# Routing constants built early in the window buffer, with finer routing pieces and keep-warm matmuls

A Trainium2 kernel in raw Bass, reviewed for correctness before it was run.

## The reference

~~~python
import numpy as np
import jax
import jax.numpy as jnp
def _softmax(x, axis=-1):
    return jax.nn.softmax(x, axis=axis)
def _gelu(x):
    return jax.nn.gelu(x, approximate=True)
def _silu(x):
    return jax.nn.silu(x)
def _sigmoid(x):
    return jax.nn.sigmoid(x)
def _layernorm(x, axis=-1, eps=1e-05):
    m = jnp.mean(x, axis=axis, keepdims=True)
    v = jnp.var(x, axis=axis, keepdims=True)
    return (x - m) / jnp.sqrt(v + eps)
def _scatter_add(tgt, idx, src, axis=0):
    return tgt.at[idx].add(src)
def _segment_sum(src, seg, n):
    return jax.ops.segment_sum(src, seg, n)
kernel_name = 'mk_gnn_ffn_d1_gnn_r32_0bfe18'
def setup_inputs(seed: int=0):
    np.random.seed(seed)
    _w = jnp.asarray
    def _rec_inputs():
        import jax
        import jax.numpy as jnp
        _gk = jax.random.key(seed)
        x = -0.0002117 + 1 * jax.random.normal(jax.random.fold_in(_gk, 1), (3125, 256), jnp.float32)
        src = jax.random.randint(jax.random.fold_in(_gk, 2), (50000,), 0, 3125, jnp.int32)
        dst = jnp.minimum((3125 * jax.random.uniform(jax.random.fold_in(_gk, 3), (50000,)) ** 2.0).astype(jnp.int32), 99999)
        _o = jnp.argsort(dst, stable=True)
        src = src[_o]
        dst = dst[_o]
        edge_weight = jax.random.uniform(jax.random.fold_in(_gk, 12), (50000,), jnp.float32, 0.0, 1)
        return (x, src, dst, edge_weight)
    x, src, dst, edge_weight = _rec_inputs()
    def _L0_gnn_setup():
        import jax, jax.numpy as jnp
        import numpy as np
        N_NODES = 3125
        N_EDGES = 50000
        D_FEAT = 256
        LAYERS = 3
        EPS = 1e-12
        def _spmm(vals, row, col, h, n_nodes):
            msgs = vals[:, None] * h[col]
            return jax.ops.segment_sum(msgs, row, num_segments=n_nodes, indices_are_sorted=True)
        def _l2_normalize(h):
            norm = jnp.sqrt(jnp.sum(h * h, axis=-1, keepdims=True))
            return h / jnp.maximum(norm, EPS)
        key = jax.random.key(seed)
        k1, k2, k3, k4 = jax.random.split(key, 4)
        x = jax.random.normal(k1, (N_NODES, D_FEAT), dtype=jnp.float32)
        vals = jax.random.uniform(k2, (N_EDGES,), dtype=jnp.float32)
        row = jnp.sort(jax.random.randint(k3, (N_EDGES,), 0, N_NODES, dtype=jnp.int32))
        col = jax.random.randint(k4, (N_EDGES,), 0, N_NODES, dtype=jnp.int32)
        return {'x': x, 'vals': vals, 'row': row, 'col': col}
    _L0_gnn_all = _L0_gnn_setup()
    _L0_gnn_in = {k: v for k, v in _L0_gnn_all.items() if k in ()}
    del _L0_gnn_all
    def _L0_ffn_setup():
        import jax, jax.numpy as jnp
        import numpy as np
        B, S, H, F, E, K = (8, 128, 256, 512, 16, 2)
        EPS = 1e-05
        key = jax.random.key(seed)
        ks = jax.random.split(key, 9)
        sc = 0.02
        return {'x': jax.random.normal(ks[0], (B, S, H), dtype=jnp.float32), 'gate_w': jax.random.normal(ks[1], (H, E), dtype=jnp.float32) * sc, 'gate_b': jnp.zeros((E,), dtype=jnp.float32), 'w1': jax.random.normal(ks[2], (E, H, F), dtype=jnp.float32) * sc, 'b1': jnp.zeros((E, F), dtype=jnp.float32), 'w2': jax.random.normal(ks[3], (E, F, H), dtype=jnp.float32) * sc, 'b2': jnp.zeros((E, H), dtype=jnp.float32), 'gamma': jnp.ones((H,), dtype=jnp.float32), 'beta': jnp.zeros((H,), dtype=jnp.float32)}
    _L0_ffn_all = _L0_ffn_setup()
    _L0_ffn_in = {k: v for k, v in _L0_ffn_all.items() if k in ('gate_w', 'gate_b', 'w1', 'b1', 'w2', 'b2', 'gamma', 'beta')}
    del _L0_ffn_all
    return {'x': x, 'src': src, 'dst': dst, 'edge_weight': edge_weight, 'L0_ffn_gate_w': _L0_ffn_in['gate_w'], 'L0_ffn_gate_b': _L0_ffn_in['gate_b'], 'L0_ffn_w1': _L0_ffn_in['w1'], 'L0_ffn_b1': _L0_ffn_in['b1'], 'L0_ffn_w2': _L0_ffn_in['w2'], 'L0_ffn_b2': _L0_ffn_in['b2'], 'L0_ffn_gamma': _L0_ffn_in['gamma'], 'L0_ffn_beta': _L0_ffn_in['beta']}
def reference(x, src, dst, edge_weight, L0_ffn_gate_w, L0_ffn_gate_b, L0_ffn_w1, L0_ffn_b1, L0_ffn_w2, L0_ffn_b2, L0_ffn_gamma, L0_ffn_beta):
    import jax
    import jax.numpy as jnp
    def _L0_gnn_ref(x, vals, row, col):
        import jax, jax.numpy as jnp
        import numpy as np
        N_NODES = 3125
        N_EDGES = 50000
        D_FEAT = 256
        LAYERS = 3
        EPS = 1e-12
        def _spmm(vals, row, col, h, n_nodes):
            msgs = vals[:, None] * h[col]
            return jax.ops.segment_sum(msgs, row, num_segments=n_nodes, indices_are_sorted=True)
        def _l2_normalize(h):
            norm = jnp.sqrt(jnp.sum(h * h, axis=-1, keepdims=True))
            return h / jnp.maximum(norm, EPS)
        n_nodes = x.shape[0]
        h = x
        acc = x
        for _ in range(LAYERS):
            h = _spmm(vals, row, col, h, n_nodes)
            h = _l2_normalize(h)
            acc = acc + h
        return acc / (LAYERS + 1)
    def _L0_ffn_ref(x, gate_w, gate_b, w1, b1, w2, b2, gamma, beta):
        import jax, jax.numpy as jnp
        import numpy as np
        B, S, H, F, E, K = (8, 128, 256, 512, 16, 2)
        EPS = 1e-05
        gate_logits = x @ gate_w + gate_b
        topk_vals, topk_idx = jax.lax.top_k(gate_logits, K)
        topk_w = jax.nn.softmax(topk_vals, axis=-1)
        h = jax.nn.relu(jnp.einsum('bsh,ehf->bsef', x, w1) + b1)
        expert_out = jnp.einsum('bsef,efh->bseh', h, w2) + b2
        sel = jnp.take_along_axis(expert_out, topk_idx[:, :, :, None], axis=2)
        moe = jnp.sum(topk_w[..., None] * sel, axis=2)
        y = x + moe
        mu = jnp.mean(y, axis=-1, keepdims=True)
        var = jnp.var(y, axis=-1, keepdims=True)
        return (y - mu) / jnp.sqrt(var + EPS) * gamma + beta
    x = x + _L0_gnn_ref(_layernorm(x, axis=-1), edge_weight, src, dst)
    x = x + _L0_ffn_ref(_layernorm(x, axis=-1)[None], L0_ffn_gate_w, L0_ffn_gate_b, L0_ffn_w1, L0_ffn_b1, L0_ffn_w2, L0_ffn_b2, L0_ffn_gamma, L0_ffn_beta)[0]
    return x
_drawn_inputs = setup_inputs
def setup_inputs(seed=0):
    import zlib
    import numpy as np
    out = dict(_drawn_inputs(seed))
    spreads = {'L0_ffn_gate_b': (0.0, 0.1),
     'L0_ffn_b1': (0.0, 0.792),
     'L0_ffn_b2': (0.0, 0.1),
     'L0_ffn_gamma': (1.0, 0.2),
     'L0_ffn_beta': (0.0, 0.1)}
    factors = {'edge_weight': 4.436}
    for name, (base, spread) in spreads.items():
        noise = np.random.default_rng([zlib.crc32(name.encode()), seed]).standard_normal(out[name].shape)
        drawn = base * np.exp(spread * noise) if base else spread * noise
        out[name] = jnp.asarray(drawn.astype(out[name].dtype))
    for name, factor in factors.items():
        out[name] = (out[name] * factor).astype(out[name].dtype)
    return out
~~~

## The kernel before

This version passed the check below.

Parts that the change does not touch are left out, as marked.

~~~python
from contextlib import ExitStack
import concourse.bass as bass
from concourse import mybir
F32 = mybir.dt.float32
F32R = mybir.dt.float32r
BF16 = mybir.dt.bfloat16
I32 = mybir.dt.int32
U32 = mybir.dt.uint32
ALU = mybir.AluOpType
ACT = mybir.ActivationFunctionType
AX = mybir.AxisListType
P = 128
MAGIC = 12582912.0
BIG = 1.0e6
class Sizes:
    def __init__(self, n, d, e, experts, f):
        self.N, self.D, self.EDGES, self.E, self.F = n, d, e, experts, f
        self.CH = -(-n // P)
        self.FULL = n // P
        self.REST = n - self.FULL * P
        self.T = -(-e // P)
        self.TG = -(-self.T // P)
# ... lines 23 to 53 left out
def phase_tables(nc, s, x, src, dst, ew, hf, x1, tab):
    with ExitStack() as ctx:
        def sb(name, shape, dt=F32):
            return ctx.enter_context(nc.sbuf_tensor(name, shape, dt))
        def sem(name):
            return ctx.enter_context(nc.semaphore(name))
        TG, ST, M, CW, CH, B = s.TG, s.STEPS, s.M, s.CW, s.CH, s.BATCH
# ... lines 61 to 92 left out
        ps_t = ctx.enter_context(nc.psum_tensor("ps_t", [P, 2, 512], F32))
        ps_e = ctx.enter_context(nc.psum_tensor("ps_e", [P, 6, 512], F32))
# ... lines 95 to 117 left out
        def _(sp):
# ... lines 119 to 127 left out
            full, tail = rows_of(x, s)
            sp.dma_start(hf[:, 0:s.FULL, :], full).then_inc(x_in, 16)
            sp.wait_ge(cleared, 4)
            sp.dma_start(hf[0:s.REST, s.FULL, :], tail).then_inc(x_in, 16)
            sp.dma_start(x1[:, 0:s.FULL, :], full).then_inc(x1_in, 16)
            sp.wait_ge(cleared, 5)
            sp.dma_start(x1[0:s.REST, s.FULL, :], tail).then_inc(x1_in, 16)
            sp.wait_ge(x1_in, 32)
        @block.gpsimd
        def _(pool):
            g = nc.gpsimd
            kw = dict(allow_small_or_imprecise_dtypes=True)
            for t in (dst_i, src_i, val, hf, x1):
                g.memset(t[:, t.shape[1] - 1, :], 0).then_inc(cleared, 1)
            g.iota(tile_id[:], pattern=[[P, TG]], base=0, channel_multiplier=1, **kw).then_inc(iotas, 1)
            g.iota(step_id[:], pattern=[[1, ST]], base=0, channel_multiplier=0, **kw).then_inc(iotas, 1)
            g.memset(ones[:], 1.0).then_inc(iotas, 1)
            g.iota(tab.key_tab[:, 0:M, :], pattern=[[1, M], [0, 2]], base=0, channel_multiplier=0, **kw)
            g.memset(tab.key_tab[:, M:P, :], -2.0)
            g.iota(tab.lo_tab[:], pattern=[[1, s.LO], [0, 2]], base=0, channel_multiplier=0, **kw)
            pool.wait_ge(rstd_ready, 2)
            pool.wait_ge(x_in, 32)
            for c in range(0, CH, 2):
                g.tensor_scalar(hf[:, c, :], hf[:, c, :], rstd[:, c:c + 1], shift[:, c:c + 1], ALU.mult, ALU.add)
# ... lines 152 to 170 left out
        def _(dve):
# ... lines 172 to 186 left out
            for k in range(TG):
                v.tensor_scalar(passed[:, k, :], step_id[:], end_step[:, k:k + 1], None,
                                ALU.is_gt).then_inc(passed_ready, 1)
            link(v.tensor_copy(src_f[:], src_i[:]))
            floor_div(v, link, hi_f[:], src_f[:], s.LO)
# ... lines 192 to 202 left out
            for k in range(TG):
                v.tensor_scalar(onehot_t[:, k, :], tile_of[:], tile_id[:, k:k + 1], None,
                                ALU.is_equal).then_inc(hot_ready, 1)
            link(v.tensor_tensor(win_of[:], step_id[:], tile_of[:], ALU.subtract))
            dve.wait_ge(x_in, 32)
            for c in range(CH):
                v.bn_stats(stats[:, c, :], hf[:, c, :]).then_inc(stats_ready, 1)
            for k in range(2):
                half = slice(k * H2, (k + 1) * H2)
                dve.wait_ge(expanded, 1 + k)
                link(v.scalar_tensor_tensor(rel[:, half], win_of[:, half], -float(M), ps_e[:, k, 0:H2],
                                            ALU.mult, ALU.add))
            v.tensor_scalar(tab.marks[:, 0, :], rel[:], -1.0, float(M), ALU.max, ALU.min).then_inc(key_ready, 1)
            for c in range(CH):
                dve.wait_ge(stats_ready, c + 1)
# ... lines 218 to 259 left out
            expand((3,), 2)
            expand((4,), 4)
            pe.wait_ge(key_ready, 1)
            expand((5,), 0)
            pe.wait_ge(copied, 2)
            expand((6,), 2)
def phase_layers(nc, s, tab, a_dram, hf, x1, moments):
    with ExitStack() as ctx:
        def sb(name, shape, dt=F32):
            return ctx.enter_context(nc.sbuf_tensor(name, shape, dt))
        def sem(name):
            return ctx.enter_context(nc.semaphore(name))
        B, M, CW, NB, LO, WINS = s.BATCH, s.M, s.CW, s.NB, s.LO, s.WINS
        BANKS, PER = 4, s.PER_BANK
        WIDE = PER * LO
        PAIRS = B // 2
        DVE_PAIRS = PAIRS // 2
        BY_ACT = B - 2 * DVE_PAIRS
        ones = sb("ones_c", [P, P])
        ident = sb("ident_c", [P, P])
        third_b = sb("third_b", [P, 2, B])
        none = sb("none", [P, 512], BF16)
        win = sb("win", [P, WINS, (B + 1) * LO])
        tabs = sem("tabs")
        third_read = sem("third_read")
        third_ready = sem("third_ready")
        key_ready = sem("key_hot_ready")
        hot_ready = sem("hot_ready_b")
        multiplied = sem("multiplied")
        windows_out = sem("windows_out")
        padded = sem("padded")
        PARTS = [slice(p, min(p + 32, M)) for p in range(0, M, 32)]
        stored = [sem(f"stored_{n}") for n in range(len(PARTS))]
        CH, D, G, PASSES = s.CH, s.D, s.GROUP, s.PASSES
        SPR = PASSES * CH
        RING = 5
        NBANK = 8
        SHIFT = 20
        X_FROM = 8
        A_AFTER = NB - 12
        LAST = {6: NB - 2, 10: NB - 1}
# ... lines 301 to 323 left out
        LINKS = 5
        with ExitStack() as early:
            lo_hot, key_hot, key_w = [early.enter_context(nc.sbuf_tensor(name, shape, BF16)) for name, shape in (
                ("lo_hot", [P, 2, PAIRS, LO, 2]), ("key_hot", [P, 2, PAIRS, P, 2]), ("key_w", [P, 2, 3, PAIRS, P, 2]))]
            ps_w = early.enter_context(nc.psum_tensor("ps_w", [P, 2, BANKS * 512], F32))
        h_both = sb("h_both", [P, CH, 2, D], F32R)
        ps = ctx.enter_context(nc.psum_tensor("ps_rows", [P, NBANK, 2 * D], F32))
# ... lines 331 to 361 left out
        def _(sp):
            first = s.W * CW
            sp.wait_ge(tabs, 3)
            sp.dma_start(a_dram.rearrange("i (c n) l -> (i c) (n l)", c=CW)[first:s.CH * P, :],
                         zeros[0:s.CH * P - first, :]).then_inc(padded, 16)
            def store(b, i):
                base = sp.value_load(tab.base[0:1, one(b)], min_val=0, max_val=s.W - 1)
                sp.wait_ge(windows_out, b + 1)
                for n, part in enumerate(PARTS):
                    if late(b, 1):
                        sp.wait_ge(stored[n], b * 16)
                    sp.dma_start(a_dram[bass.DynSlice(base, B), part, :].rearrange("i p l -> p i l"),
                                 win[part, i, 0:B * LO].rearrange("p (i l) -> p i l", l=LO)).then_inc(stored[n], 16)
            sp.wait_ge(padded, 16)
            def written(k):
# ... lines 377 to 386 left out
            for b in range(NB - len(LAST)):
                store(b, b % WINS)
                if A_AFTER <= b < A_AFTER + RING:
                    k = b - A_AFTER
                    for done in stored:
                        sp.wait_ge(done, 16 * written(k))
                    load(0, k)
            for j in range(RING, SPR + RING):
                if j < CH:
                    for done in stored:
                        sp.wait_ge(done, 16 * written(j))
                load(0, j)
                if j in LAST:
# ... lines 400 to 405 left out
        @block.gpsimd
        def _(pool):
            g = nc.gpsimd
            g.memset(none[:], 0.0).then_inc(tabs, 1)
            g.memset(zeros[:], 0.0).then_inc(tabs, 1)
            g.memset(win[:, :, B * LO:(B + 1) * LO], 0.0).then_inc(tabs, 1)
            g.memset(ones[:], 1.0).then_inc(tabs, 1)
            pool.wait_ge(tabs, 4)
            g.affine_select(out=ident[:], in_=ones[:], pattern=[[1, P]], compare_op=ALU.is_equal,
                            fill=0.0, base=0, channel_multiplier=-1).then_inc(tabs, 1)
        @block.scalar
        def _(act):
            def third(b, u):
                if late(b, 2):
                    act.wait_ge(multiplied, b - 1)
                    act.wait_ge(third_ready, (b - 1) * BY_ACT)
                nc.scalar.activation(third_b[:, u, :], tab.marks[:, 4, steps(b)], ACT.Copy).then_inc(third_read, 1)
                act.wait_ge(third_read, b + 1)
                act.wait_ge(key_ready, b + 1)
# ... lines 425 to 427 left out
            def empty(b, i):
                if late(b, WINS):
                    for done in stored:
                        act.wait_ge(done, (b - 3) * 16)
                act.wait_ge(multiplied, b + 1)
                for bank in range(BANKS):
                    ins = nc.scalar.activation(win[:, i, bank * WIDE:(bank + 1) * WIDE],
# ... lines 435 to 447 left out
            def h_high_of(layer, c):
                act.wait_ge(scaled, layer * CH + (c + 1))
                a.activation(h_both[:, c, 0, :], hf[:, c, :], ACT.Copy).then_inc(h_high_ready, 1)
            def evacuate(layer, w):
                act.wait_ge(step_done, layer * SPR + CH * (w + 1))
# ... lines 453 to 457 left out
            def square(layer, w):
                for c in chunks(w):
                    act.wait_ge(joined, layer * CH + (c + 1))
                    if c:
                        act.wait_ge(squared, layer * CH + c)
                    a.activation(squares[:], hf[:, c, :], ACT.Square, accum_out=ssq[:, c:c + 1]).then_inc(squared, 1)
            def roots(layer, w):
                act.wait_ge(clamped, layer * PASSES + (w + 1))
# ... lines 466 to 503 left out
        def _(dve):
# ... lines 505 to 508 left out
            def one_hots(b, u):
                if late(b, 2):
                    dve.wait_ge(multiplied, b - 1)
                    dve.wait_ge(third_ready, (b - 1) * BY_ACT)
                v.tensor_tensor(key_hot[:, u, :, :, :], tab.key_tab[:].unsqueeze(1).broadcast_to([P, PAIRS, P, 2]),
                                mark(b, 0, P), ALU.is_equal).then_inc(key_ready, 1)
                v.tensor_tensor(lo_hot[:, u, :, :, :], tab.lo_tab[:].unsqueeze(1).broadcast_to([P, PAIRS, LO, 2]),
                                mark(b, 1, LO), ALU.is_equal).then_inc(hot_ready, 1)
            def weigh(b, u, k):
                n = DVE_PAIRS if k == 2 else PAIRS
# ... lines 519 to 557 left out
            def scale(w):
                for c in chunks(w):
                    v.tensor_scalar(hf[:, c, :], hf[:, c, :], rinv[:, c:c + 1], None, ALU.mult).then_inc(scaled, 1)
            def add_input(cs):
                for c in cs:
                    v.scalar_tensor_tensor(x1[:, c, :], hf[:, c, :], 1.0 / (s.LAYERS + 1), x1[:, c, :],
# ... lines 564 to 620 left out
        def _(pe):
            mm = nc.tensor.matmul
            pe.wait_ge(tabs, 5)
            def multiply(b, i):
                u = i % 2
# ... lines 626 to 647 left out
                if late(b, 1):
                    pe.wait_ge(windows_out, b)
                    ins = mm(ps_w[:, u, bass.DynSlice(places[0], LO)], ident[:, :],
                             win[:, (i - 1) % WINS, bass.DynSlice(slot, LO)],
                             start=False, stop=False, skip_group_check=True)
                ins.then_inc(multiplied, 1)
            batches(pe, multiply)
            def step(layer, w, c, u, first, last):
# ... lines 656 to 669 left out
                ins.then_inc(step_done, 1)
            pe.wait_ge(windows_out, NB)
            with pe.Fori(0, s.LAYERS) as layer:
                for w in range(PASSES):
                    for c in range(RING):
                        step(layer, w, c, c, c == 0, False)
                    with pe.Fori(1, CH // RING - 1) as it:
                        for u in range(RING):
                            step(layer, w, it * RING + u, u, False, False)
                    for u in range(RING):
                        step(layer, w, CH - RING + u, u, False, u == RING - 1)
def phase_route(nc, s, moments, x1, y, gate_w, gate_b, b1, beta, routes, y_dram, x1_dram):
    with ExitStack() as ctx:
        def sb(name, shape, dt=F32):
            return ctx.enter_context(nc.sbuf_tensor(name, shape, dt))
        def sem(name):
            return ctx.enter_context(nc.semaphore(name))
        CH, D, E, MT, F4 = s.CH, s.D, s.E, s.MT, s.F // P
        NS = MT * s.TB // P
        AHEAD = 6
        K2 = 2 * CH
        KD = D // P
        mv = sb("mv_y", [P, CH, 2])
        std = sb("std_y", [P, CH])
        rstd = sb("rstd_y", [P, CH])
        fix = sb("fix_y", [P, CH])
        shift = sb("shift_y", [P, CH])
        ident = sb("ident", [P, P])
        yT = sb("yT", [P, 4, KD, P])
        gw = sb("gw", [P, KD, E])
        gb = sb("gb", [P, E])
        bt = sb("bt", [P, D])
        b1_sb = sb("b1_sb", [E, s.F])
        logits = sb("logits", [P, CH, E])
        top = sb("top", [P, CH, 8])
        top_i = sb("top_i", [P, CH, 8], U32)
        gap = sb("gap", [P, CH])
        ex = sb("ex", [P, CH])
        den = sb("den", [P, CH])
        choice = sb("choice", [P, 2, CH])
        node_id = sb("node_id2", [P, CH])
        absent = sb("absent", [P, CH])
        e_row = sb("e_row", [P, E])
        e_part = sb("e_part", [P, 1])
        t_row = sb("t_row", [P, MT])
        all_ones = sb("all_ones", [P, E * K2])
        ones_b = sb("ones_b", [P, P], BF16)
        below = sb("below", [P, P], BF16)
        chosen = sb("chosen", [P, E, K2])
        running = sb("running", [P, E, K2])
        place = sb("place", [P, E, K2])
        count_f = sb("count_f", [P, E])
        count_b = sb("count_b", [P, E], BF16)
        prior = sb("prior", [P, E])
# ... lines 724 to 729 left out
        expert_hot = sb("expert_hot", [P, MT])
        place_i = sb("place_i", [P, K2], I32)
        hi_i = sb("place_hi_i", [P, K2], I32)
        lo_i = sb("place_lo_i", [P, K2], I32)
        hi_b = sb("place_hi", [P, K2], BF16)
        lo_b = sb("place_lo", [P, K2], BF16)
        chunk_no = sb("chunk_no", [P, 2, CH], BF16)
        lo_tab = sb("lo_tab_s", [P, P, K2], BF16)
        hi_tab = sb("hi_tab_s", [P, NS, K2], BF16)
        lo_hot = sb("lo_hot_s", [P, P, K2], BF16)
        hi_hot = sb("hi_hot_s", [P, NS, K2], BF16)
        hi_no = sb("hi_no_s", [P, 2, NS, K2], BF16)
        slot_part = sb("slot_part", [P, NS])
        slot_chunk = sb("slot_chunk", [P, NS])
        slot_half = sb("slot_half", [P, NS])
        slot_row = sb("slot_row", [P, NS])
        spare_row = sb("spare_row", [P, NS])
        ps_s = ctx.enter_context(nc.psum_tensor("ps_s", [P, 512], F32))
        ps_y = ctx.enter_context(nc.psum_tensor("ps_y", [P, 4, 4, P], F32))
        ps_l = ctx.enter_context(nc.psum_tensor("ps_l", [P, 512], F32))
        ps_c = ctx.enter_context(nc.psum_tensor("ps_c", [P, 512], F32))
        ps_b = ctx.enter_context(nc.psum_tensor("ps_b", [P, 512], F32))
        consts_in = sem("consts_in")
        tabs = sem("tabs_y")
        link_dve = sem("link_y")
        beta_added = sem("beta_added")
        y_stored = sem("y_stored")
        mv_ready = sem("mv_y_ready")
        std_ready = sem("std_y_ready")
        shift_ready = sem("shift_ready")
# ... lines 760 to 778 left out
        def _(sp):
            sp.dma_start(gw[:, :, :], gate_w.rearrange("(k p) e -> p k e", p=P)).then_inc(consts_in, 16)
            sp.dma_start(gb[:, :], gate_b.rearrange("(a e) -> a e", a=1).broadcast_to([P, E])).then_inc(consts_in, 16)
            sp.dma_start(bt[:, :], beta.rearrange("(a e) -> a e", a=1).broadcast_to([P, D])).then_inc(consts_in, 16)
            sp.dma_start(b1_sb[:, :], b1).then_inc(consts_in, 16)
            full, tail = rows_of(y_dram, s)
            G = s.FULL // 4
            for n in range(4):
                sp.wait_ge(y_even, -(-(n + 1) * G // 2))
                sp.wait_ge(y_odd, (n + 1) * G // 2)
                sp.dma_start(full[:, n * G:(n + 1) * G, :], y[:, n * G:(n + 1) * G, :]).then_inc(y_stored, 16)
            sp.wait_ge(y_even, (CH + 1) // 2)
            sp.dma_start(tail, y[0:s.REST, s.FULL, :]).then_inc(y_stored, 16)
            full, tail = rows_of(x1_dram, s)
            sp.wait_ge(beta_added, s.FULL)
            sp.dma_start(full, x1[:, 0:s.FULL, :]).then_inc(y_stored, 16)
            sp.wait_ge(beta_added, CH)
            sp.dma_start(tail, x1[0:s.REST, s.FULL, :]).then_inc(y_stored, 16)
            sp.wait_ge(y_stored, 16 * 7)
        @block.gpsimd
        def _(pool):
            g = nc.gpsimd
            kw = dict(allow_small_or_imprecise_dtypes=True)
            g.memset(all_ones[:], 1.0).then_inc(tabs, 1)
            g.memset(ones_b[:], 1.0).then_inc(tabs, 1)
            pool.wait_ge(tabs, 2)
            g.affine_select(out=ident[:], in_=all_ones[:, 0:P], pattern=[[1, P]], compare_op=ALU.is_equal,
                            fill=0.0, base=0, channel_multiplier=-1).then_inc(tabs, 1)
            g.affine_select(out=below[:], in_=ones_b[:], pattern=[[1, P]], compare_op=ALU.is_gt,
                            fill=0.0, base=0, channel_multiplier=-1).then_inc(tabs, 1)
            g.iota(node_id[:], pattern=[[P, CH]], base=0, channel_multiplier=1, **kw).then_inc(tabs, 1)
            g.iota(e_row[:], pattern=[[1, E]], base=0, channel_multiplier=0, **kw).then_inc(tabs, 1)
            g.iota(e_part[:], pattern=[[0, 1]], base=0, channel_multiplier=1, **kw).then_inc(tabs, 1)
            g.iota(t_row[:], pattern=[[1, MT]], base=0, channel_multiplier=0, **kw).then_inc(tabs, 1)
            g.iota(lo_tab[:], pattern=[[1, P], [0, K2]], base=0, channel_multiplier=0, **kw).then_inc(tabs, 1)
            g.iota(hi_tab[:], pattern=[[1, NS], [0, K2]], base=0, channel_multiplier=0, **kw).then_inc(tabs, 1)
            g.iota(chunk_no[:], pattern=[[CH, 2], [1, CH]], base=1, channel_multiplier=0, **kw).then_inc(tabs, 1)
            g.iota(spare_row[:], pattern=[[P, NS]], base=(2 * CH + 1) * P, channel_multiplier=1, **kw).then_inc(tabs, 1)
            pool.wait_ge(consts_in, 64)
            for c in range(CH):
                pool.wait_ge((y_odd if c % 2 else y_even), c // 2 + 1)
                g.tensor_tensor(x1[:, c, :], x1[:, c, :], bt[:], ALU.add).then_inc(beta_added, 1)
        @block.scalar
        def _(act):
            a = nc.scalar
            act.wait_ge(mv_ready, 1)
            a.activation(std[:], mv[:, :, 1], ACT.Sqrt).then_inc(std_ready, 1)
# ... lines 826 to 831 left out
            for c in range(0, CH + AHEAD, 2):
                if c < CH:
                    a.activation(y[:, c, :], x1[:, c, :], ACT.Identity, bias=shift[:, c:c + 1],
                                 scale=rstd[:, c:c + 1]).then_inc(y_even, 1)
                if c >= AHEAD and c - AHEAD < CH:
                    copy_turned(c - AHEAD)
            act.wait_ge(gap_ready, 1)
            a.activation(ex[:], gap[:], ACT.Exp).then_inc(exp_ready, 1)
            for k in range(2):
                act.wait_ge(hi_hot_ready, k + 1)
                js = slice(k * CH, (k + 1) * CH)
                a.activation(hi_no[:, 1, :, js], hi_hot[:, :, js], ACT.Copy, scale=e_part[:]).then_inc(numbered, 1)
            act.wait_ge(b1_ready, 1)
            a.activation(routes.b1[:].rearrange("p t f -> p f t"),
                         ps_b[:, 0:F4 * MT].rearrange("p (f t) -> p f t", t=MT), ACT.Copy)
        @block.vector
        def _(dve):
# ... lines 849 to 869 left out
            for c in range(1, CH + AHEAD, 2):
                if c < CH:
                    v.tensor_scalar(y[:, c, :], x1[:, c, :], rstd[:, c:c + 1], shift[:, c:c + 1],
                                    ALU.mult, ALU.add).then_inc(y_odd, 1)
                if c >= AHEAD + 1 and c - AHEAD < CH:
                    copy_turned(c - AHEAD)
# ... lines 876 to 880 left out
                v.max(top[:, c, :], logits[:, c, :]).then_inc(topped, 1)
            for c in range(CH):
                dve.wait_ge(topped, c + 1)
                ins = v.max_index(top_i[:, c, :], top[:, c, :], logits[:, c, :])
            link(ins)
            v.tensor_tensor(gap[:], top[:, :, 1], top[:, :, 0], ALU.subtract).then_inc(gap_ready, 1)
            dve.wait_ge(tabs, 12)
            link(v.tensor_scalar(absent[:], node_id[:], float(s.N) - 0.5, 100.0, ALU.is_gt, ALU.mult))
            for k in range(2):
                link(v.tensor_copy(choice[:, k, :], top_i[:, :, k]))
                link(v.tensor_tensor(choice[:, k, :], choice[:, k, :], absent[:], ALU.add))
            flat = choice[:].rearrange("p k c -> p (k c)")
            link(v.tensor_tensor(chosen[:], flat.unsqueeze(1).broadcast_to([P, E, K2]),
# ... lines 894 to 917 left out
            link(v.tensor_scalar(hi_i[:], place_i[:], 7, None, ALU.arith_shift_right))
            link(v.tensor_scalar(lo_i[:], place_i[:], 127, None, ALU.bitwise_and))
            link(v.tensor_copy(hi_b[:], hi_i[:]))
            link(v.tensor_copy(lo_b[:], lo_i[:]))
            link(v.tensor_tensor(hi_b[:].rearrange("p (k c) -> p k c", k=2), hi_b[:].rearrange("p (k c) -> p k c", k=2),
                                 absent[:].unsqueeze(1).broadcast_to([P, 2, CH]), ALU.add))
            for k in range(2):
                js = slice(k * CH, (k + 1) * CH)
                v.tensor_tensor(hi_hot[:, :, js], hi_tab[:, :, js], hi_b[:, js].unsqueeze(1).broadcast_to([P, NS, CH]),
                                ALU.is_equal).then_inc(hi_hot_ready, 1)
                v.tensor_tensor(lo_hot[:, :, js], lo_tab[:, :, js], lo_b[:, js].unsqueeze(1).broadcast_to([P, P, CH]),
                                ALU.is_equal).then_inc(split_ready, 1)
                dve.wait_ge(hi_hot_ready, k + 1)
                v.tensor_tensor(hi_no[:, 0, :, js], hi_hot[:, :, js],
                                chunk_no[:, k, :].unsqueeze(1).broadcast_to([P, NS, CH]),
                                ALU.mult).then_inc(split_ready, 1)
            link(v.tensor_tensor(past[:], t_row[:].unsqueeze(2).broadcast_to([P, MT, E]),
                                 tile_end[:].unsqueeze(1).broadcast_to([P, MT, E]), ALU.is_ge))
            link(v.tensor_reduce(expert_f[:], past[:], AX.X, ALU.add))
            link(v.tensor_scalar(expert_f[:], expert_f[:], float(E - 1), None, ALU.min))
            link(v.tensor_copy(routes.expert[:], expert_f[:]))
            v.tensor_scalar(expert_hot[:], expert_f[:], e_part[:], None, ALU.is_equal).then_inc(hot_ready, 1)
            dve.wait_ge(slots_ready, 1)
            link(v.tensor_copy(slot_part[:], ps_s[:, NS:2 * NS]))
# ... lines 942 to 946 left out
            v.scalar_tensor_tensor(routes.token[:], slot_half[:], float(P), slot_part[:], ALU.mult, ALU.add)
            link(v.scalar_tensor_tensor(spare_row[:], slot_chunk[:], -0.5, spare_row[:], ALU.is_lt, ALU.mult))
            v.tensor_tensor(routes.row[:], slot_row[:], spare_row[:], ALU.add)
        @block.tensor
        def _(pe):
            t = nc.tensor
            pe.wait_ge(tabs, 4)
            pe.wait_ge(consts_in, 64)
            def gate(c):
                pe.wait_ge((turned_odd if c % 2 else turned_even), c // 2 + 1)
                for k in range(KD):
                    ins = t.matmul(ps_l[:, c * E:(c + 1) * E], yT[:, c % 4, k, :], gw[:, k, :],
                                   start=(k == 0), stop=(k == KD - 1))
                ins.then_inc(gated, 1)
            for c in range(CH):
                pe.wait_ge((y_odd if c % 2 else y_even), c // 2 + 1)
                if c >= 4:
                    pe.wait_ge((turned_odd if c % 2 else turned_even), (c - 4) // 2 + 1)
                for k in range(KD):
                    ins = t.transpose(ps_y[:, c % 4, k, :], y[:, c, k * P:(k + 1) * P], ident[:, :])
                ins.then_inc(turned, 1)
                if c >= 2:
                    gate(c - 2)
            gate(CH - 2)
            gate(CH - 1)
            pe.wait_ge(counts, 1)
            t.matmul(ps_c[:, 0:E], ones_b[:, :], count_b[:, :], start=True, stop=True)
            t.matmul(ps_c[:, E:2 * E], below[:, :], count_b[:, :], start=True, stop=True).then_inc(counted, 1)
            for j in range(K2):
                if j % CH == 0:
                    pe.wait_ge(split_ready, 2 * (j // CH + 1))
                    pe.wait_ge(numbered, j // CH + 1)
                ins = t.matmul(ps_s[:, 0:2 * NS], lo_hot[:, :, j], hi_no[:, :, :, j].rearrange("p a b -> p (a b)"),
                               start=(j == 0), stop=(j == K2 - 1))
            ins.then_inc(slots_ready, 1)
            pe.wait_ge(hot_ready, 1)
            for f in range(F4):
                ins = t.matmul(ps_b[:, f * MT:(f + 1) * MT], b1_sb[:, f * P:(f + 1) * P], expert_hot[0:E, :],
                               start=True, stop=True)
            ins.then_inc(b1_ready, 1)
class Routes:
    def __init__(self, nc, ctx, s):
        def sb(name, shape, dt=F32):
            return ctx.enter_context(nc.sbuf_tensor(name, shape, dt))
        self.weight = sb("r_weight", [P, 2, s.CH])
        self.token = sb("r_token", [P, s.MT * s.TB // P], U32)
        self.row = sb("r_row", [P, s.MT * s.TB // P], U32)
        self.expert = sb("r_expert", [P, s.MT], I32)
        self.b1 = sb("r_b1", [P, s.MT, s.F // P])
def phase_experts(nc, s, routes, w1, w2, b2, y_dram, moe_dram):
    with ExitStack() as ctx:
        def sb(name, shape, dt=F32):
            return ctx.enter_context(nc.sbuf_tensor(name, shape, dt))
        def sem(name):
            return ctx.enter_context(nc.semaphore(name))
        D, F, MT, TB = s.D, s.F, s.MT, s.TB
        KD, KF, HALVES = D // P, F // P, TB // P
        WN = KD * F
# ... lines 1005 to 1018 left out
        ps_x = ctx.enter_context(nc.psum_tensor("ps_x", [P, 2, KD, TB], F32))
        ps_h = ctx.enter_context(nc.psum_tensor("ps_h", [P, 2, KF, TB], F32))
        ps_o = ctx.enter_context(nc.psum_tensor("ps_o", [P, 2, HALVES, D], F32))
# ... lines 1022 to 1058 left out
        def experts_of(engine, t, n):
# ... lines 1060 to 1062 left out
            return values
        def of_expert(tile, e):
            return tile[:, bass.DynSlice(e, 1), :].rearrange("p a n -> p (a n)")
        @block.sync
# ... lines 1067 to 1077 left out
        @block.gpsimd
        def _(pool):
            g = nc.gpsimd
            g.memset(ones[:], 1.0).then_inc(tabs, 1)
            pool.wait_ge(tabs, 1)
            g.affine_select(out=ident[:], in_=ones[:], pattern=[[1, P]], compare_op=ALU.is_equal,
                            fill=0.0, base=0, channel_multiplier=-1).then_inc(tabs, 1)
            def gather(t):
                if t >= 2:
                    pool.wait_ge(x_turned, t - 1)
                for h in range(HALVES):
                    g.indirect_dma_start(
# ... lines 1090 to 1093 left out
            def scatter(t):
                pool.wait_ge(y_ready, (t + 1) * HALVES)
                for h in range(HALVES):
                    g.indirect_dma_start(
# ... lines 1098 to 1106 left out
            for u in range(2):
                pool.wait_ge(y_stored[u], 16 * HALVES * (MT // 2))
        @block.scalar
        def _(act):
# ... lines 1111 to 1132 left out
            def load_b2(t, u, e):
                if late(t, 2):
                    act.wait_ge(y_ready, (t - 1) * HALVES)
                act.dma_start(b2_t[:, u, :], b2[bass.DynSlice(e, 1), :].broadcast_to([P, D])).then_inc(b2_loaded[u], 16)
            def run(t, u):
                if there(t):
# ... lines 1139 to 1195 left out
        def _(pe):
# ... lines 1197 to 1235 left out
            def run(t, u):
# ... lines 1237 to 1240 left out
                if there(t - 1):
                    second(t - 1, 1 - u)
            pe.wait_ge(tabs, 2)
            turn(0, 0)
            iterations(pe, MT - 2, run)
            for t in (MT - 1, MT):
                run(t, t % 2)
def phase_combine(nc, s, routes, gamma, x1_dram, y_dram, moe_dram, out):
    with ExitStack() as ctx:
        def sb(name, shape, dt=F32):
            return ctx.enter_context(nc.sbuf_tensor(name, shape, dt))
        def sem(name):
            return ctx.enter_context(nc.semaphore(name))
        CH, D = s.CH, s.D
        cuts = [0, 2, 6, 11, 16, 20, 23, CH]
        GROUPS = [range(a, b) for a, b in zip(cuts, cuts[1:])]
        NG = len(GROUPS)
# ... lines 1258 to 1285 left out
        def _(sp):
            sp.dma_start(gm[:, :], gamma.rearrange("(a e) -> a e", a=1).broadcast_to([P, D])).then_inc(gm_in, 16)
            def load(dram, tile, into, g):
                full, tail = rows_of(dram, s)
                cs = slice(GROUPS[g].start, min(GROUPS[g].stop, s.FULL))
                sp.dma_start(tile[:, cs, :], full[:, cs, :]).then_inc(into, 16)
                if g == NG - 1:
                    sp.dma_start(tile[0:s.REST, s.FULL, :], tail).then_inc(into, 16)
            for g in range(NG):
                load(y_dram, y, y_in[g], g)
# ... lines 1296 to 1300 left out
            for c in range(CH):
                sp.wait_ge(done, c + 1)
                sp.dma_start(out[c * P:c * P + rows(c), :], y[0:rows(c), c, :]).then_inc(stored, 16)
            sp.wait_ge(stored, 16 * CH)
        @block.scalar
        def _(act):
# ... lines 1307 to 1318 left out
        def _(dve):
# ... lines 1320 to 1328 left out
            def finish(g):
# ... lines 1330 to 1334 left out
                for c in GROUPS[g]:
                    n = rows(c)
                    dve.wait_ge(scaled, c + 1)
                    v.tensor_tensor(y[0:n, c, :], y[0:n, c, :], x1[0:n, c, :], ALU.add).then_inc(done, 1)
            n_mixed = 0
            for g in range(NG):
# ... lines 1341 to 1352 left out
                for c in cs:
                    dve.wait_ge(mixed, n_mixed - G + (c - cs.start) + 1)
                    v.bn_stats(stats[0:rows(c), c, :], y[0:rows(c), c, :]).then_inc(stats_ready, 1)
                for c in cs:
# ... lines 1357 to 1369 left out
class Tables:
    def __init__(self, nc, ctx, s):
        def sb(name, shape, dt=F32):
            return ctx.enter_context(nc.sbuf_tensor(name, shape, dt))
# ... lines 1374 to 1378 left out
def program(nc, x, src, dst, edge_weight, gate_w, gate_b, w1, b1, w2, b2, gamma, beta, out):
    s = Sizes(x.shape[0], x.shape[1], src.shape[0], gate_w.shape[1], w1.shape[2])
    a_dram = nc.dram_tensor("a_rows", [s.WALL, s.M, s.LO], F32, kind="Internal").ap()
    y_dram = nc.dram_tensor("tokens", [s.N, s.D], F32, kind="Internal").ap()
    x1_dram = nc.dram_tensor("x1_beta", [s.N, s.D], F32, kind="Internal").ap()
    moe_dram = nc.dram_tensor("results", [2 * s.CH * P + s.MT * s.TB, s.D], F32, kind="Internal").ap()
    with ExitStack() as ctx:
        routes = Routes(nc, ctx, s)
        with ExitStack() as nodes:
            x1, hf = [nodes.enter_context(nc.sbuf_tensor(name, [P, s.CH, s.D], F32))
                      for name in ("x1", "hf")]
            moments = nodes.enter_context(nc.sbuf_tensor("moments", [P, s.CH, 6], F32))
            with ExitStack() as stairs:
                tab = Tables(nc, stairs, s)
                phase_tables(nc, s, x, src, dst, edge_weight, hf, x1, tab)
                phase_layers(nc, s, tab, a_dram, hf, x1, moments)
            y = hf
            phase_route(nc, s, moments, x1, y, gate_w, gate_b, b1, beta, routes, y_dram, x1_dram)
        phase_experts(nc, s, routes, w1, w2, b2, y_dram, moe_dram)
        phase_combine(nc, s, routes, gamma, x1_dram, y_dram, moe_dram, out)
NAMES = ["x", "src", "dst", "edge_weight", "L0_ffn_gate_w", "L0_ffn_gate_b", "L0_ffn_w1", "L0_ffn_b1",
         "L0_ffn_w2", "L0_ffn_b2", "L0_ffn_gamma", "L0_ffn_beta"]
def kernel(**inputs):
    import numpy as np
# ... lines 1403 to 1406 left out
    for name in NAMES:
        a = np.ascontiguousarray(inputs[name])
        arrays["in_" + name] = a
        aps.append(nc.dram_tensor("in_" + name, a.shape, mybir.dt.from_np(a.dtype), kind="ExternalInput").ap())
    out = nc.dram_tensor("out", inputs["x"].shape, F32, kind="ExternalOutput").ap()
# ... lines 1412 to 1415 left out
~~~

## The change

The routing phase used to begin by having GpSimd build its identity, triangular mask, iotas and comparison tables. These are now built during the graph layers, in the space of the window buffer `win`, once the last window has been stored and multiplied; `win` is moved to an outer scope so that the contents survive into routing. The one-hot work of routing is cut from two halves into four pieces so that VectorE, ScalarE and TensorE overlap sooner. Dummy matmuls on zeros keep TensorE busy across its waits, and the beta addition starts only after every token row has been normalised.

~~~diff
--- before.py
+++ after.py
@@ -262,9 +262,9 @@
             pe.wait_ge(key_ready, 1)
             expand((5,), 0)
             pe.wait_ge(copied, 2)
             expand((6,), 2)
-def phase_layers(nc, s, tab, a_dram, hf, x1, moments):
+def phase_layers(nc, s, tab, a_dram, hf, x1, moments, win, consts):
     with ExitStack() as ctx:
         def sb(name, shape, dt=F32):
             return ctx.enter_context(nc.sbuf_tensor(name, shape, dt))
         def sem(name):
@@ -278,17 +278,17 @@
         ones = sb("ones_c", [P, P])
         ident = sb("ident_c", [P, P])
         third_b = sb("third_b", [P, 2, B])
         none = sb("none", [P, 512], BF16)
-        win = sb("win", [P, WINS, (B + 1) * LO])
         tabs = sem("tabs")
         third_read = sem("third_read")
         third_ready = sem("third_ready")
         key_ready = sem("key_hot_ready")
         hot_ready = sem("hot_ready_b")
         multiplied = sem("multiplied")
         windows_out = sem("windows_out")
         padded = sem("padded")
+        const_ready = sem("const_ready")
         PARTS = [slice(p, min(p + 32, M)) for p in range(0, M, 32)]
         stored = [sem(f"stored_{n}") for n in range(len(PARTS))]
         CH, D, G, PASSES = s.CH, s.D, s.GROUP, s.PASSES
         SPR = PASSES * CH
@@ -412,8 +412,30 @@
             g.memset(ones[:], 1.0).then_inc(tabs, 1)
             pool.wait_ge(tabs, 4)
             g.affine_select(out=ident[:], in_=ones[:], pattern=[[1, P]], compare_op=ALU.is_equal,
                             fill=0.0, base=0, channel_multiplier=-1).then_inc(tabs, 1)
+            kw = dict(allow_small_or_imprecise_dtypes=True)
+            for done in stored:
+                pool.wait_ge(done, 16 * NB)
+            pool.wait_ge(multiplied, NB)
+            E, MT, K2 = s.E, s.MT, 2 * s.CH
+            NS = MT * s.TB // P
+            g.memset(consts.all_ones, 1.0).then_inc(const_ready, 1)
+            g.memset(consts.ones_b, 1.0).then_inc(const_ready, 1)
+            g.memset(consts.none, 0.0)
+            pool.wait_ge(const_ready, 2)
+            g.affine_select(out=consts.ident, in_=consts.all_ones[:, 0:P], pattern=[[1, P]], compare_op=ALU.is_equal,
+                            fill=0.0, base=0, channel_multiplier=-1)
+            g.affine_select(out=consts.below, in_=consts.ones_b, pattern=[[1, P]], compare_op=ALU.is_gt,
+                            fill=0.0, base=0, channel_multiplier=-1)
+            g.iota(consts.node_id, pattern=[[P, CH]], base=0, channel_multiplier=1, **kw)
+            g.iota(consts.e_row, pattern=[[1, E]], base=0, channel_multiplier=0, **kw)
+            g.iota(consts.e_part, pattern=[[0, 1]], base=0, channel_multiplier=1, **kw)
+            g.iota(consts.t_row, pattern=[[1, MT]], base=0, channel_multiplier=0, **kw)
+            g.iota(consts.lo_tab, pattern=[[1, P], [0, K2]], base=0, channel_multiplier=0, **kw)
+            g.iota(consts.hi_tab, pattern=[[1, NS], [0, K2]], base=0, channel_multiplier=0, **kw)
+            g.iota(consts.chunk_no, pattern=[[CH, 2], [1, CH]], base=1, channel_multiplier=0, **kw)
+            g.iota(consts.spare_row, pattern=[[P, NS]], base=(2 * CH + 1) * P, channel_multiplier=1, **kw)
         @block.scalar
         def _(act):
             def third(b, u):
                 if late(b, 2):
@@ -677,9 +699,9 @@
                         for u in range(RING):
                             step(layer, w, it * RING + u, u, False, False)
                     for u in range(RING):
                         step(layer, w, CH - RING + u, u, False, u == RING - 1)
-def phase_route(nc, s, moments, x1, y, gate_w, gate_b, b1, beta, routes, y_dram, x1_dram):
+def phase_route(nc, s, consts, moments, x1, y, gate_w, gate_b, b1, beta, routes, y_dram, x1_dram):
     with ExitStack() as ctx:
         def sb(name, shape, dt=F32):
             return ctx.enter_context(nc.sbuf_tensor(name, shape, dt))
         def sem(name):
@@ -688,14 +710,18 @@
         NS = MT * s.TB // P
         AHEAD = 6
         K2 = 2 * CH
         KD = D // P
+        ident, none, ones_b, below = consts.ident, consts.none, consts.ones_b, consts.below
+        all_ones, node_id, e_row, e_part = consts.all_ones, consts.node_id, consts.e_row, consts.e_part
+        t_row, spare_row, chunk_no = consts.t_row, consts.spare_row, consts.chunk_no
+        lo_tab, hi_tab = consts.lo_tab, consts.hi_tab
+        PIECES = [(k, slice(a, b)) for k in range(2) for a, b in ((0, CH // 2), (CH // 2, CH))]
         mv = sb("mv_y", [P, CH, 2])
         std = sb("std_y", [P, CH])
         rstd = sb("rstd_y", [P, CH])
         fix = sb("fix_y", [P, CH])
         shift = sb("shift_y", [P, CH])
-        ident = sb("ident", [P, P])
         yT = sb("yT", [P, 4, KD, P])
         gw = sb("gw", [P, KD, E])
         gb = sb("gb", [P, E])
         bt = sb("bt", [P, D])
@@ -706,16 +732,9 @@
         gap = sb("gap", [P, CH])
         ex = sb("ex", [P, CH])
         den = sb("den", [P, CH])
         choice = sb("choice", [P, 2, CH])
-        node_id = sb("node_id2", [P, CH])
         absent = sb("absent", [P, CH])
-        e_row = sb("e_row", [P, E])
-        e_part = sb("e_part", [P, 1])
-        t_row = sb("t_row", [P, MT])
-        all_ones = sb("all_ones", [P, E * K2])
-        ones_b = sb("ones_b", [P, P], BF16)
-        below = sb("below", [P, P], BF16)
         chosen = sb("chosen", [P, E, K2])
         running = sb("running", [P, E, K2])
         place = sb("place", [P, E, K2])
         count_f = sb("count_f", [P, E])
@@ -732,26 +751,21 @@
         hi_i = sb("place_hi_i", [P, K2], I32)
         lo_i = sb("place_lo_i", [P, K2], I32)
         hi_b = sb("place_hi", [P, K2], BF16)
         lo_b = sb("place_lo", [P, K2], BF16)
-        chunk_no = sb("chunk_no", [P, 2, CH], BF16)
-        lo_tab = sb("lo_tab_s", [P, P, K2], BF16)
-        hi_tab = sb("hi_tab_s", [P, NS, K2], BF16)
         lo_hot = sb("lo_hot_s", [P, P, K2], BF16)
         hi_hot = sb("hi_hot_s", [P, NS, K2], BF16)
         hi_no = sb("hi_no_s", [P, 2, NS, K2], BF16)
         slot_part = sb("slot_part", [P, NS])
         slot_chunk = sb("slot_chunk", [P, NS])
         slot_half = sb("slot_half", [P, NS])
         slot_row = sb("slot_row", [P, NS])
-        spare_row = sb("spare_row", [P, NS])
         ps_s = ctx.enter_context(nc.psum_tensor("ps_s", [P, 512], F32))
         ps_y = ctx.enter_context(nc.psum_tensor("ps_y", [P, 4, 4, P], F32))
         ps_l = ctx.enter_context(nc.psum_tensor("ps_l", [P, 512], F32))
         ps_c = ctx.enter_context(nc.psum_tensor("ps_c", [P, 512], F32))
         ps_b = ctx.enter_context(nc.psum_tensor("ps_b", [P, 512], F32))
         consts_in = sem("consts_in")
-        tabs = sem("tabs_y")
         link_dve = sem("link_y")
         beta_added = sem("beta_added")
         y_stored = sem("y_stored")
         mv_ready = sem("mv_y_ready")
@@ -797,27 +811,12 @@
             sp.wait_ge(y_stored, 16 * 7)
         @block.gpsimd
         def _(pool):
             g = nc.gpsimd
-            kw = dict(allow_small_or_imprecise_dtypes=True)
-            g.memset(all_ones[:], 1.0).then_inc(tabs, 1)
-            g.memset(ones_b[:], 1.0).then_inc(tabs, 1)
-            pool.wait_ge(tabs, 2)
-            g.affine_select(out=ident[:], in_=all_ones[:, 0:P], pattern=[[1, P]], compare_op=ALU.is_equal,
-                            fill=0.0, base=0, channel_multiplier=-1).then_inc(tabs, 1)
-            g.affine_select(out=below[:], in_=ones_b[:], pattern=[[1, P]], compare_op=ALU.is_gt,
-                            fill=0.0, base=0, channel_multiplier=-1).then_inc(tabs, 1)
-            g.iota(node_id[:], pattern=[[P, CH]], base=0, channel_multiplier=1, **kw).then_inc(tabs, 1)
-            g.iota(e_row[:], pattern=[[1, E]], base=0, channel_multiplier=0, **kw).then_inc(tabs, 1)
-            g.iota(e_part[:], pattern=[[0, 1]], base=0, channel_multiplier=1, **kw).then_inc(tabs, 1)
-            g.iota(t_row[:], pattern=[[1, MT]], base=0, channel_multiplier=0, **kw).then_inc(tabs, 1)
-            g.iota(lo_tab[:], pattern=[[1, P], [0, K2]], base=0, channel_multiplier=0, **kw).then_inc(tabs, 1)
-            g.iota(hi_tab[:], pattern=[[1, NS], [0, K2]], base=0, channel_multiplier=0, **kw).then_inc(tabs, 1)
-            g.iota(chunk_no[:], pattern=[[CH, 2], [1, CH]], base=1, channel_multiplier=0, **kw).then_inc(tabs, 1)
-            g.iota(spare_row[:], pattern=[[P, NS]], base=(2 * CH + 1) * P, channel_multiplier=1, **kw).then_inc(tabs, 1)
             pool.wait_ge(consts_in, 64)
+            pool.wait_ge(y_odd, CH // 2)
+            pool.wait_ge(y_even, (CH + 1) // 2)
             for c in range(CH):
-                pool.wait_ge((y_odd if c % 2 else y_even), c // 2 + 1)
                 g.tensor_tensor(x1[:, c, :], x1[:, c, :], bt[:], ALU.add).then_inc(beta_added, 1)
         @block.scalar
         def _(act):
             a = nc.scalar
@@ -836,11 +835,11 @@
                 if c >= AHEAD and c - AHEAD < CH:
                     copy_turned(c - AHEAD)
             act.wait_ge(gap_ready, 1)
             a.activation(ex[:], gap[:], ACT.Exp).then_inc(exp_ready, 1)
-            for k in range(2):
-                act.wait_ge(hi_hot_ready, k + 1)
-                js = slice(k * CH, (k + 1) * CH)
+            for n, (k, cs) in enumerate(PIECES):
+                act.wait_ge(hi_hot_ready, n + 1)
+                js = slice(k * CH + cs.start, k * CH + cs.stop)
                 a.activation(hi_no[:, 1, :, js], hi_hot[:, :, js], ACT.Copy, scale=e_part[:]).then_inc(numbered, 1)
             act.wait_ge(b1_ready, 1)
             a.activation(routes.b1[:].rearrange("p t f -> p f t"),
                          ps_b[:, 0:F4 * MT].rearrange("p (f t) -> p f t", t=MT), ACT.Copy)
@@ -883,9 +882,8 @@
                 dve.wait_ge(topped, c + 1)
                 ins = v.max_index(top_i[:, c, :], top[:, c, :], logits[:, c, :])
             link(ins)
             v.tensor_tensor(gap[:], top[:, :, 1], top[:, :, 0], ALU.subtract).then_inc(gap_ready, 1)
-            dve.wait_ge(tabs, 12)
             link(v.tensor_scalar(absent[:], node_id[:], float(s.N) - 0.5, 100.0, ALU.is_gt, ALU.mult))
             for k in range(2):
                 link(v.tensor_copy(choice[:, k, :], top_i[:, :, k]))
                 link(v.tensor_tensor(choice[:, k, :], choice[:, k, :], absent[:], ALU.add))
@@ -920,17 +918,18 @@
             link(v.tensor_copy(hi_b[:], hi_i[:]))
             link(v.tensor_copy(lo_b[:], lo_i[:]))
             link(v.tensor_tensor(hi_b[:].rearrange("p (k c) -> p k c", k=2), hi_b[:].rearrange("p (k c) -> p k c", k=2),
                                  absent[:].unsqueeze(1).broadcast_to([P, 2, CH]), ALU.add))
-            for k in range(2):
-                js = slice(k * CH, (k + 1) * CH)
-                v.tensor_tensor(hi_hot[:, :, js], hi_tab[:, :, js], hi_b[:, js].unsqueeze(1).broadcast_to([P, NS, CH]),
+            for n, (k, cs) in enumerate(PIECES):
+                js = slice(k * CH + cs.start, k * CH + cs.stop)
+                C = cs.stop - cs.start
+                v.tensor_tensor(hi_hot[:, :, js], hi_tab[:, :, js], hi_b[:, js].unsqueeze(1).broadcast_to([P, NS, C]),
                                 ALU.is_equal).then_inc(hi_hot_ready, 1)
-                v.tensor_tensor(lo_hot[:, :, js], lo_tab[:, :, js], lo_b[:, js].unsqueeze(1).broadcast_to([P, P, CH]),
+                v.tensor_tensor(lo_hot[:, :, js], lo_tab[:, :, js], lo_b[:, js].unsqueeze(1).broadcast_to([P, P, C]),
                                 ALU.is_equal).then_inc(split_ready, 1)
-                dve.wait_ge(hi_hot_ready, k + 1)
+                dve.wait_ge(hi_hot_ready, n + 1)
                 v.tensor_tensor(hi_no[:, 0, :, js], hi_hot[:, :, js],
-                                chunk_no[:, k, :].unsqueeze(1).broadcast_to([P, NS, CH]),
+                                chunk_no[:, k, cs].unsqueeze(1).broadcast_to([P, NS, C]),
                                 ALU.mult).then_inc(split_ready, 1)
             link(v.tensor_tensor(past[:], t_row[:].unsqueeze(2).broadcast_to([P, MT, E]),
                                  tile_end[:].unsqueeze(1).broadcast_to([P, MT, E]), ALU.is_ge))
             link(v.tensor_reduce(expert_f[:], past[:], AX.X, ALU.add))
@@ -949,9 +948,12 @@
             v.tensor_tensor(routes.row[:], slot_row[:], spare_row[:], ALU.add)
         @block.tensor
         def _(pe):
             t = nc.tensor
-            pe.wait_ge(tabs, 4)
+            def idle(n):
+                for _ in range(n):
+                    t.matmul(ps_b[:, :], none[:, 0:P], none[:, :], start=True, stop=True)
+            idle(14)
             pe.wait_ge(consts_in, 64)
             def gate(c):
                 pe.wait_ge((turned_odd if c % 2 else turned_even), c // 2 + 1)
                 for k in range(KD):
@@ -968,23 +970,50 @@
                 if c >= 2:
                     gate(c - 2)
             gate(CH - 2)
             gate(CH - 1)
+            idle(42)
             pe.wait_ge(counts, 1)
             t.matmul(ps_c[:, 0:E], ones_b[:, :], count_b[:, :], start=True, stop=True)
             t.matmul(ps_c[:, E:2 * E], below[:, :], count_b[:, :], start=True, stop=True).then_inc(counted, 1)
-            for j in range(K2):
-                if j % CH == 0:
-                    pe.wait_ge(split_ready, 2 * (j // CH + 1))
-                    pe.wait_ge(numbered, j // CH + 1)
-                ins = t.matmul(ps_s[:, 0:2 * NS], lo_hot[:, :, j], hi_no[:, :, :, j].rearrange("p a b -> p (a b)"),
-                               start=(j == 0), stop=(j == K2 - 1))
+            idle(28)
+            for n, (k, cs) in enumerate(PIECES):
+                pe.wait_ge(split_ready, 2 * (n + 1))
+                pe.wait_ge(numbered, n + 1)
+                for j in range(k * CH + cs.start, k * CH + cs.stop):
+                    ins = t.matmul(ps_s[:, 0:2 * NS], lo_hot[:, :, j], hi_no[:, :, :, j].rearrange("p a b -> p (a b)"),
+                                   start=(j == 0), stop=(j == K2 - 1))
             ins.then_inc(slots_ready, 1)
             pe.wait_ge(hot_ready, 1)
             for f in range(F4):
                 ins = t.matmul(ps_b[:, f * MT:(f + 1) * MT], b1_sb[:, f * P:(f + 1) * P], expert_hot[0:E, :],
                                start=True, stop=True)
             ins.then_inc(b1_ready, 1)
+class RouteConstants:
+    def __init__(self, s, win):
+        words = win[:].rearrange("p i n -> p (i n)")
+        at = [0]
+        def take(n, dt):
+            per = 2 if dt == BF16 else 1
+            used = -(-n // per)
+            tile = words[:, at[0]:at[0] + used]
+            at[0] += used
+            return tile.bitcast(BF16)[:, 0:n] if dt == BF16 else tile
+        E, K2, MT = s.E, 2 * s.CH, s.MT
+        NS = MT * s.TB // P
+        self.all_ones = take(E * K2, F32)
+        self.ident = take(P, F32)
+        self.node_id = take(s.CH, F32)
+        self.e_row = take(E, F32)
+        self.e_part = take(1, F32)
+        self.t_row = take(MT, F32)
+        self.spare_row = take(NS, F32)
+        self.ones_b = take(P, BF16)
+        self.below = take(P, BF16)
+        self.none = take(512, BF16)
+        self.chunk_no = take(K2, BF16).rearrange("p (k c) -> p k c", k=2)
+        self.lo_tab = take(P * K2, BF16).rearrange("p (l j) -> p l j", j=K2)
+        self.hi_tab = take(NS * K2, BF16).rearrange("p (l j) -> p l j", j=K2)
 class Routes:
     def __init__(self, nc, ctx, s):
         def sb(name, shape, dt=F32):
             return ctx.enter_context(nc.sbuf_tensor(name, shape, dt))
@@ -1387,14 +1416,16 @@
         with ExitStack() as nodes:
             x1, hf = [nodes.enter_context(nc.sbuf_tensor(name, [P, s.CH, s.D], F32))
                       for name in ("x1", "hf")]
             moments = nodes.enter_context(nc.sbuf_tensor("moments", [P, s.CH, 6], F32))
+            win = nodes.enter_context(nc.sbuf_tensor("win", [P, s.WINS, (s.BATCH + 1) * s.LO], F32))
+            consts = RouteConstants(s, win)
             with ExitStack() as stairs:
                 tab = Tables(nc, stairs, s)
                 phase_tables(nc, s, x, src, dst, edge_weight, hf, x1, tab)
-                phase_layers(nc, s, tab, a_dram, hf, x1, moments)
+                phase_layers(nc, s, tab, a_dram, hf, x1, moments, win, consts)
             y = hf
-            phase_route(nc, s, moments, x1, y, gate_w, gate_b, b1, beta, routes, y_dram, x1_dram)
+            phase_route(nc, s, consts, moments, x1, y, gate_w, gate_b, b1, beta, routes, y_dram, x1_dram)
         phase_experts(nc, s, routes, w1, w2, b2, y_dram, moe_dram)
         phase_combine(nc, s, routes, gamma, x1_dram, y_dram, moe_dram, out)
 NAMES = ["x", "src", "dst", "edge_weight", "L0_ffn_gate_w", "L0_ffn_gate_b", "L0_ffn_w1", "L0_ffn_b1",
          "L0_ffn_w2", "L0_ffn_b2", "L0_ffn_gamma", "L0_ffn_beta"]
~~~

## The check

The check is the build for the chip, then a run in the instruction-level simulator with its race detector on. The run must end, and the outputs must be finite and agree with the reference within bounds. The ways it can end:

A. it passes
B. a data race: two accesses to the same memory (SBUF, PSUM or DRAM) that nothing orders, a PSUM bank conflict among them
C. a semaphore race: a wait that different increments can meet, or an increment or clear that is not ordered with a wait and can change what the wait sees
D. deadlock or hang: instructions wait on each other for ever, whether the build finds the cycle, the simulator stops, or the run times out
E. NaN or inf turns up in an output or on the way
F. wrong values: finite, but they differ from the reference by more than the check allows
G. a read of memory that was never written or still holds another tile's data, or an access out of bounds
H. the build refuses the kernel: no space, an operand or instruction that the hardware rules do not allow, or a check of the builder such as low-precision accumulation
I. the chip stops the program with an error

## The review, before the run

**Overlay of constants on `win` (highest risk).**
- ScalarE writes `win`. The store DMAs read it, and TensorE reads the previous window through `win[:, (i - 1) % WINS, ...]`.
- GpSimd now overwrites it after `pool.wait_ge(done, 16 * NB)` on every part and `pool.wait_ge(multiplied, NB)`.
- Each `store` adds 16 to each `stored[n]`. NB − 2 stores come from the first loop and two from `LAST`, so 16·NB is the final total and is reached only when every read has landed.
- `multiplied` rises once per batch, so NB covers the last carry read and the reads of the zero pad.
- ScalarE's writes, including partitions above M, are ordered through `windows_out`, SP, the DMA and `stored`.
- SP and TensorE need only the first five `tabs` increments from GpSimd, which precede the new waits. No cycle arises.
- The six hidden lines that begin in the `LAST` branch are an unseen link.

**Within GpSimd.** `ident` and `below` read `all_ones` and `ones_b` after `const_ready` reaches 2. No other new instruction reads a constant. The early pad memset of `win` was already waited for through `tabs`.

**Across phases.** The constants carry no final semaphore, and the `tabs_y` waits are gone. The passing version already depends on the block end in this way: `routes.row` and `routes.b1` are written last without an increment and used in the next phase.

**Space and layout.**
- CH = 25, K2 = 50, E = 16. With TB = 256 and MT about 40, NS is about 80.
- Words taken: 800 + 128 + 25 + 16 + 1 + 40 + 80 + 64 + 64 + 256 + 25 + 3200 + 2000, about 6,700.
- `ps_e[:, k, 0:H2]` bounds the steps near 1,024, which suggests LO = 128 and B = 16. The wait `(b - 3) * 16` suggests WINS = 4. `win` then has 4·17·128 = 8,704 words, so the constants fit.
- Every view starts on a 4-byte word. The bf16 counts are even, so `bitcast(BF16)[:, 0:n]` loses nothing.
- `win` now also occupies about 34 KiB during `phase_tables`. With `x1` and `hf` (50 KiB) and several tables of 4 to 16 KiB, an estimate of roughly 175 KiB stays under the usable 208 KiB. Some of those tensors are hidden. Layers holds the same total as before, and routing swaps about 27 KiB of private tables for `win`.

**Idle matmuls.**
- `none` is zeroed in the preceding phase. They write only `ps_b`, 512 fp32 columns, exactly one bank, with start and stop set.
- `ps_s`, `ps_y`, `ps_l`, `ps_c` and `ps_b` use 1 + 4 + 1 + 1 + 1 = 8 banks, so no other engine touches that bank meanwhile.
- The real `ps_b` matmuls follow in TensorE order with `start=True`. ScalarE reads only after `b1_ready`, and no idle matmul follows.

**Four pieces.**
- `PIECES` covers columns 0–12, 12–25, 25–37 and 37–50.
- `hi_hot_ready` reaches 4, `numbered` 4 and `split_ready` 8. The waits n + 1, n + 1 and 2(n + 1) match.
- The matmuls still visit j = 0..49 in order with one start and one stop.
- TensorE reads column j while later columns are being written. These are disjoint elements, and the passing version already interleaved its halves the same way, including the odd bf16 boundary at column 25.
- Broadcast shapes use C = 12 or 13, matching `chunk_no[:, k, cs]`.

**Beta.** GpSimd waits for `y_odd` 12 and `y_even` 13, exactly the totals. No producer of `y` depends on `beta_added`. All reads of `x1` for `y` finish before it changes, and the stores still wait for `beta_added`.

**Numerics.** Values and dtypes of the constants are unchanged. The bf16 iotas stay at or below 127, so they are exact. `spare_row` is altered once, as before.

Least trust: the `win` overlay, namely the hidden last stores, the longer lifetime's SBUF cost in `phase_tables`, and the width-changing `bitcast`. None yields a concrete failure.

A 0.85, B 0.04, C 0.01, D 0.01, E 0.01, F 0.02, G 0.01, H 0.04, I 0.01

Forecast: A.

## The result

The version passed the check. It also gave the right result on a Trainium2 chip.

## Which parts matter

Each of these was run through the same check:

- the change without its part at lines 753 to 887 (from `tabs = sem("tabs_y")`) of the kernel before: failed with a data race ("RaceCondition: Single-core race (core 0) / READ(win) without proper synchronization with prior op WRITE(win) which is Pool instruction #50, but this READ is only synchronized with Pool instructions through #47. / Prior Instruction I-11450 :  PL TensorScalarAffineSelect wait:S[tabs_y]>=2 out=[dt.float32@win_set+800:[[8320, 128], [1, 128]]] in=[R[Pool_zero], dt.float32@win_set:[[8320, 128], [1, 128]]] base=0 pattern=[[1, 128]] channel_multiplier=-1 compare_op=AluOpType.is_equal fill_value=nan  update:S[tabs_y]++1")

## Why

The riskiest step is giving the memory of `win` a second owner. Three orderings have to hold.

**Old owner against new writer.** GpSimd starts overwriting only after `for done in stored: pool.wait_ge(done, 16 * NB)` and `pool.wait_ge(multiplied, NB)`.
- Each `store` adds 16 to every `stored[n]`, once per batch. The final total therefore means that every store DMA has finished reading `win`.
- ScalarE's window writes come before those DMAs through `sp.wait_ge(windows_out, b + 1)`.
- TensorE reads the previous window for the carry and increments `multiplied` once per batch, so NB covers the last such read.

The `multiplied` wait orders the carry read directly. That order also appears to follow from the full `stored` total, because `empty` runs `act.wait_ge(multiplied, b + 1)` before ScalarE writes the window that `windows_out` releases to the store. Waiting for a smaller `stored` total would leave DMA reads open. Neither wait was changed in a run.

**New writer against the routing readers.** Most of the moved instructions carry no increment, and routing no longer has `tabs`. The order comes from the end of the layers block.

The failed run supports this. It restored the routing-phase builders, which now write into `win`, while TensorE's old `pe.wait_ge(tabs, 4)` stayed replaced by `idle(14)`. The detector named the write at `win_set+800`. That is word 800, where `take` puts `ident` after the E·K2 = 16·50 words of `all_ones`.

The write is "Pool instruction #50", and the read is synchronised "only" through #47. In code order the two memsets come just before that `affine_select`, so #48 and #49 fit them. Everything earlier on GpSimd was then already ordered with the reader.

The message does not name the reader. The only printed routing read of `ident` is TensorE's transpose. In the full change GpSimd does not write these constants during routing, so that unordered pair is gone.

**Within GpSimd.** `pool.wait_ge(const_ready, 2)` puts both memsets before the two `affine_select` instructions that read them.

**Counts.** `PIECES` has four entries. `hi_hot_ready` and `numbered` reach 4 and `split_ready` reaches 8, which match the waits `n + 1`, `n + 1` and `2 * (n + 1)`.

The failed run also restored ScalarE's two-trip loop, whose two `numbered` increments could not meet TensorE's later waits for 3 and 4. The race was reported first, so that stall was not seen.

**Space.** The tool text gives `win` 8320 words per partition. The constants take 4579 + MT + 26·NS words. With the estimates MT = 40 and NS = 80 that is 6699. The build also accepted the longer life of `win`.

**Dummy matmuls.** They write all 512 columns of `ps_b`, one bank. They precede the real bias matmuls in TensorE order, and those begin with `start=True`. ScalarE reads the bank only after `b1_ready`.

**Beta.** The waits for `CH // 2` = 12 and `(CH + 1) // 2` = 13 are the exact totals, and no producer of `y` waits on `beta_added`.

**Not settled.** The last two stores lie in left-out lines. No run removes the overlay waits, the four-piece split or the dummy matmuls one at a time, and no timing is shown.

## On a chip

This version also gave the right result on a Trainium2 chip, so correctness was not left to the simulator alone. Whether the dummy matmuls keep TensorE's clock up is open: the Trainium skill's page "TensorE: Matmul & The Clock Gate" says the clock follows recent activity in a free-running window, and no timing is shown for this kernel.

## The review in hindsight

The forecast was right. The deciding step was the ordering across phases: the constants "carry no final semaphore", and the review accepted this because the passing version already relies on the block end for `routes.row` and `routes.b1`. The failed run bears that out, since its read was ordered with GpSimd work up to #47 and not with the routing-phase builder at #50.

One estimate was wrong. The review took "LO = 128 and B = 16" and got "4·17·128 = 8,704 words", while the tool text shows a row of 8320. The sizes are set in left-out lines, so this was a guess, and the estimate of 6,700 words still fits. The margin it implied was too large by 384 words.

## What to carry to other kernels

When constants move into memory that an earlier phase owned, move every builder and every wait as one set. Here, restoring the builders in the later phase while the reader's wait stayed removed was enough for a data race.

For each reader, name what orders it after the last writer, whether a semaphore or the end of a block. For the new writer, count the semaphores that prove every old read and write is finished, the DMA reads included.
